# A change to a kernel

A Trainium2 kernel in Tile for eight cores. Each change is traced through the code before it is run; then its result is given, and at the end why.

## The inputs

From the reference program:

~~~python
kernel_name = 'mk_macaron_d1_jaxref_r8_2dfe1f'
_drawn_inputs = setup_float32
def setup_float32(seed: int=0):
    np.random.seed(seed)
    _w = jnp.asarray
    def _L0_attn_setup():
        import jax, jax.numpy as jnp
        import numpy as np
        HEADS = 16
        DIM_HEAD = 64
        SEG = 64
        THETA = 10000.0
        NEG_INF = -1e+30
        def _rotate_half(t):
            t2 = t.reshape(*t.shape[:-1], t.shape[-1] // 2, 2)
            return jnp.stack((-t2[..., 1], t2[..., 0]), axis=-1).reshape(t.shape)
        key = jax.random.key(0)
        ks = jax.random.split(key, 4)
        b, n, d = (2, 512, 128)
        dim_inner = HEADS * DIM_HEAD
        seq = jax.random.normal(ks[0], (b, n, d), dtype=jnp.float32)
        g_norm = jnp.ones((d,), dtype=jnp.float32)
        W_qkv = jax.random.normal(ks[1], (d, 3 * dim_inner), dtype=jnp.float32) * d ** (-0.5)
        W_out = jax.random.normal(ks[2], (dim_inner, d), dtype=jnp.float32) * dim_inner ** (-0.5)
        pm = jax.random.normal(ks[3], (2, HEADS, 16, DIM_HEAD), dtype=jnp.float32) * 0.02
        return {'seq': seq, 'g_norm': g_norm, 'W_qkv': W_qkv, 'W_out': W_out, 'pm': pm}
    _L0_attn_in = _L0_attn_setup()
    def _L0_ffn_setup():
        import jax, jax.numpy as jnp
        import numpy as np
        D_MODEL = 128
        N_EXPERTS = 8
        TOP_K = 2
        HIDDEN = 4 * D_MODEL
        key = jax.random.key(0)
        ks = jax.random.split(key, 6)
        B, S = (2, 256)
        x = jax.random.normal(ks[0], (B, S, D_MODEL), dtype=jnp.float32)
        shared_w1 = jax.random.normal(ks[1], (HIDDEN, D_MODEL), dtype=jnp.float32) * 0.02
        shared_w2 = jax.random.normal(ks[2], (D_MODEL, HIDDEN), dtype=jnp.float32) * 0.02
        experts_w1 = jax.random.normal(ks[3], (N_EXPERTS, HIDDEN, D_MODEL), dtype=jnp.float32) * 0.02
        experts_w2 = jax.random.normal(ks[4], (N_EXPERTS, D_MODEL, HIDDEN), dtype=jnp.float32) * 0.02
        gate_w = jax.random.normal(ks[5], (N_EXPERTS, D_MODEL), dtype=jnp.float32) * 0.02
        return {'x': x, 'shared_w1': shared_w1, 'shared_w2': shared_w2, 'experts_w1': experts_w1, 'experts_w2': experts_w2, 'gate_w': gate_w}
    _L0_ffn_in = _L0_ffn_setup()
    _d = {'L0_attn_seq': _L0_attn_in['seq'], 'L0_attn_g_norm': _L0_attn_in['g_norm'], 'L0_attn_W_qkv': _L0_attn_in['W_qkv'], 'L0_attn_W_out': _L0_attn_in['W_out'], 'L0_attn_pm': _L0_attn_in['pm'], 'L0_ffn_shared_w1': _L0_ffn_in['shared_w1'], 'L0_ffn_shared_w2': _L0_ffn_in['shared_w2'], 'L0_ffn_experts_w1': _L0_ffn_in['experts_w1'], 'L0_ffn_experts_w2': _L0_ffn_in['experts_w2'], 'L0_ffn_gate_w': _L0_ffn_in['gate_w']}
    _x0 = _d['L0_attn_seq']
    _d['L0_attn_seq'] = jax.random.normal(jax.random.fold_in(jax.random.key(0), 1), (8, 256, 128), dtype=_x0.dtype)
    del _x0
    return _d
def setup_float32(seed=0):
    import zlib
    import numpy as np
    out = dict(_drawn_inputs(seed))
    spreads = {'L0_attn_g_norm': (1.0, 0.2)}
    factors = {'L0_attn_pm': 31.897}
    for name, (base, spread) in spreads.items():
        noise = np.random.default_rng([zlib.crc32(name.encode()), seed]).standard_normal(out[name].shape)
        drawn = base * np.exp(spread * noise) if base else spread * noise
        out[name] = jnp.asarray(drawn.astype(out[name].dtype))
    for name, factor in factors.items():
        out[name] = (out[name] * factor).astype(out[name].dtype)
    return out
def setup_inputs():
    return {k: jnp.asarray(v).astype(jnp.bfloat16) for k, v in setup_float32(0).items()}
~~~

## The kernel

This version passes the check below.

~~~python
import numpy as np
import ml_dtypes
import concourse.bass as bass
import concourse.tile as tile
from concourse import mybir
BF = mybir.dt.bfloat16
F32 = mybir.dt.float32
AF = mybir.ActivationFunctionType
OP = mybir.AluOpType
AX = mybir.AxisListType
NEG = -1.0e30
BIG = 3.0e38
EPS_LN = 1e-5
EPS_RMS = float(np.finfo(np.float32).eps)
NWARM = 17
EPS_ATT = EPS_RMS * EPS_LN / (1.0 + EPS_RMS)
ALL = [list(range(8))]
def input_shard_spec():
    return {"L0_attn_seq": (("core_a", "core_b", "hbm"), None, None)}
def _consts():
    p = np.arange(128)
    c = p % 32
    t = np.arange(256)
    inv = 1.0 / (np.float32(10000.0) ** (np.arange(0, 64, 2, dtype=np.float32) / np.float32(64)))
    ang = t[None, :].astype(np.float32) * inv[c][:, None]
    cos, sin = np.cos(ang), np.sin(ang)
    i64 = np.arange(64)
    mask = np.where(i64[None, :] <= (p % 64)[:, None], 0.0, NEG)
    maskT = np.zeros((128, 64))
    maskT[64:] = np.where(i64[:, None] <= i64[None, :], 0.0, NEG)
    idd = np.concatenate([np.eye(64)] * 2)
    lsel = np.zeros((128, 4, 2, 64))
    psel = np.zeros((128, 2, 4, 16))
    dlt = np.zeros((128, 4))
    for seg in range(2):
        for h4 in range(4):
            for g in range(4):
                r = 32 * seg + h4 * 4 + g
                lsel[r, h4, seg] = -1.0
                psel[r, seg, h4] = -1.0
                dlt[r, g] = 1.0
    lsel[64:] = np.eye(64)[:, None, None, :]
    rt = np.zeros((128, 4, 64))
    rt[64:] = maskT[64:, None, :]
    hm = np.zeros((128, 8))
    sm = np.zeros((128, 2))
    for r in range(128):
        hm[r, r // 32] = 1.0
        hm[r, 4 + (r // 16) % 4] = 1.0
        sm[r, r // 64] = 1.0
    parts = [("ident", np.eye(128)), ("hm", hm), ("idd", idd), ("dlt", dlt), ("sm", sm), ("mask", mask), ("cos", cos), ("sin", sin),
             ("lsel", lsel.reshape(128, -1)), ("psel", psel.reshape(128, -1)), ("rt", rt.reshape(128, -1)), ("rt1", rt.reshape(128, -1))]
    off, o = {}, 0
    for n, a in parts:
        off[n] = (o, o + a.shape[1])
        o += a.shape[1]
    arr = np.concatenate([a for _, a in parts], axis=1).astype(ml_dtypes.bfloat16)
    return arr, off
def kernel(tc, ins, outs):
    nc = tc.nc
    with tc.tile_pool(name="w", bufs=1) as wp, tc.tile_pool(name="sb", bufs=1) as sb, \
            tc.tile_pool(name="wk", bufs=2) as wk:
        _body(nc, tc, ins, outs, wp, sb, wk)
def _body(nc, tc, ins, outs, wp, sb, wk):
    pp = tc.psum_pool(name="ps", bufs=1)
    ppool = pp.__enter__()
    ps = dict(n=0, h=[], y=[])
    def banks(h=None, y=None, hl="", yl=""):
        ps["h"], ps["y"] = h or ps["h"], y or ps["y"]
        ps["hl"], ps["yl"] = [int(c) for c in hl], [int(c) for c in yl]
    def bank(kind):
        if ps[kind + "l"]:
            return ps[kind + "l"].pop(0)
        ps[kind].append(ps[kind].pop(0))
        return ps[kind][-1]
    banks(hl="020020420420", yl="456" "6745" "67676767453")
    def ptile(shape, dt, b):
        ps["n"] += 1
        return ppool.tile(shape, dt, name=f"ps{ps['n']}", offset=2048 * b)
    def hps():
        return ptile([128, 2, 512], F32, bank("h"))
    def yps(shape=(128, 512), dt=F32):
        return ptile(list(shape), dt, bank("y"))
    arr, off = _consts()
    NA = off["hm"][1]
    cd = nc.inline_tensor(arr, name="kconst")
    xin = ins["L0_attn_seq"][0].rearrange("(c p) d -> p c d", p=128)
    xbf = sb.tile([128, 2, 128], BF, name="xbf")
    nc.sync.dma_start(out=xbf[:], in_=xin)
    warm = wp.tile([128, 256], BF, name="warm")
    nc.vector.memset(warm[:], 0.0)
    tiny = wp.tile([1, 8], F32, name="tiny")
    nc.scalar.activation(tiny[:, 0:1], warm[0:1, 0:1], AF.Silu)
    cst = wp.tile([128, arr.shape[1]], BF, name="cst")
    nc.scalar.dma_start(out=cst[:, 0:NA], in_=cd[:, 0:NA])
    def C(n, rows=slice(0, 128)):
        a, b = off[n]
        return cst[rows, a:b]
    ident = C("ident")
    gw = wp.tile([8, 128], BF, name="gw")
    nc.scalar.dma_start(out=gw[:], in_=ins["L0_ffn_gate_w"][:, :])
    gn = wp.tile([128, 1], BF, name="gn")
    nc.scalar.dma_start(out=gn[:], in_=ins["L0_attn_g_norm"].rearrange("(d o) -> d o", o=1))
    pmk = wp.tile([16, 1024], BF, name="pmk")
    nc.scalar.dma_start(out=pmk[:].rearrange("p (h d) -> p h d", d=64), in_=ins["L0_attn_pm"][0].rearrange("h p d -> p h d"))
    s1n = wp.tile([128, 4, 128], BF, name="s1n")
    nc.scalar.dma_start(out=s1n[:], in_=ins["L0_ffn_shared_w1"].rearrange("(p c) d -> p c d", c=4))
    s2n = wp.tile([128, 512], BF, name="s2n")
    nc.scalar.dma_start(out=s2n[:], in_=ins["L0_ffn_shared_w2"][:, :])
    w1T, w2T = [], []
    w1d = ins["L0_ffn_experts_w1"].rearrange("e h d -> (e h) d")
    w2d = ins["L0_ffn_experts_w2"].rearrange("e d h -> (e d) h")
    pmv = wp.tile([128, 4, 64], BF, name="pmv")
    def pm_loads():
        for s in range(2):
            nc.gpsimd.dma_start(out=pmv[64 * s:64 * s + 64], in_=ins["L0_attn_pm"][1].rearrange("(g h) p d -> (h p) g d", h=4))
    w1t, w2t = [], []
    for lo in range(0, 8, 2):
        w1t.append(wp.tile([128, 1, 1024], BF, name=f"w1_{lo}"))
        w2t.append(wp.tile([128, 4, 256], BF, name=f"w2_{lo}"))
        for r in range(2):
            w1T.append(lambda c, a=w1t[-1], r=r: a[:, 0, r * 512 + c * 128: r * 512 + c * 128 + 128])
            w2T.append(lambda c, b=w2t[-1], r=r: b[:, c, r * 128:(r + 1) * 128])
    for w, k in ((1, 0), (2, 0), (1, 1), (2, 1), (1, 2), (1, 3), (2, 2), (2, 3)):
        if w == 1:
            nc.sync.dma_start_transpose(out=w1t[k][:], in_=w1d[k * 1024:k * 1024 + 1024, :])
        else:
            nc.sync.dma_start_transpose(out=w2t[k][:], in_=w2d[k * 256:k * 256 + 256, :])
    sw1 = wp.tile([128, 4, 128], BF, name="sw1")
    sw2 = wp.tile([128, 4, 128], BF, name="sw2")
    w1T.append(lambda c: sw1[:, c, :])
    w2T.append(lambda c: sw2[:, c, :])
    wq = wp.tile([128, 3072], BF, name="wq")
    nc.sync.dma_start(out=wq[:, 0:2048], in_=ins["L0_attn_W_qkv"][:, 0:2048])
    nc.sync.dma_start(out=cst[:, NA:], in_=cd[:, NA:])
    nc.sync.dma_start(out=wq[:, 2048:3072], in_=ins["L0_attn_W_qkv"][:, 2048:3072])
    wo = wp.tile([128, 8, 128], BF, name="wo")
    nc.sync.dma_start(out=wo[:], in_=ins["L0_attn_W_out"].rearrange("(c p) d -> p c d", p=128))
    mhalf = wp.tile([128, 2], F32, name="mhalf")
    nc.gpsimd.memset(mhalf[:], -0.5)
    mv = wp.tile([128, 2, 8], F32, name="mv")
    nc.gpsimd.memset(mv[:], -BIG)
    lx = wp.tile([128, 2, 16], F32, name="lx")
    nc.gpsimd.memset(lx[:], -BIG)
    lsel, psel = C("lsel").rearrange("p (h j) -> p h j", j=128), C("psel")
    RT = [C(n).rearrange("p (g i) -> p g i", i=64) for n in ("rt", "rt1")]
    m2, vaug = [], []
    for T in range(2):
        c = wp.tile([128, 32], BF, name=f"m2_{T}")
        nc.gpsimd.memset(c[:], 0.0)
        m2.append(c)
        c = wp.tile([128, 16, 65], BF, name=f"vaug{T}")
        nc.gpsimd.memset(c[:, :, 64:65], 1.0)
        vaug.append(c)
    gwT = wp.tile([128, 8], BF, name="gwT")
    def ln_stats(xts, eps):
        n = len(xts)
        mvv = wk.tile([128, 2, 2], F32, name="bnag", tag="bnag")
        sts = []
        for xt in xts:
            st = wk.tile([128, 6], F32, name="bnst", tag="bnst")
            nc.vector.bn_stats(st[:], xt)
            sts.append(st)
        for i in range(n):
            nc.vector.bn_aggr(mvv[:, i], sts[i][:])
        rs = wk.tile([128, 2], F32, name="rs", tag="rs")
        nc.vector.tensor_scalar(mvv[:, 0:n, 1], mvv[:, 0:n, 1], scalar1=eps, scalar2=None, op0=OP.add)
        nc.gpsimd.tensor_tensor(rs[:, 0:n], mvv[:, 0:n, 1], mhalf[:, 0:n], OP.pow)
        return [(mvv[:, i], rs[:, i:i + 1]) for i in range(n)]
    def ln_xn(xt, mr):
        xn = wk.tile([128, 128], BF, name="xn", tag="xn")
        nc.vector.tensor_scalar(xn[:], xt, scalar1=mr[0][:, 0:1], scalar2=mr[1], op0=OP.subtract, op1=OP.mult)
        return xn
    def ln_tr(xn, big=False):
        if big:
            tp = hps()[:, 0, 0:64].bitcast(BF)
        else:
            tp = yps((128, 128), BF)[:]
        nc.tensor.transpose(tp, xn[:], ident)
        return tp
    def ln_evac(dst, tp, scale=None):
        if scale is None:
            nc.vector.tensor_copy(dst, tp)
        else:
            nc.vector.tensor_scalar(dst, tp, scalar1=scale, scalar2=None, op0=OP.mult)
    def gate_pe(xnTs):
        lp = yps()
        for i, x in enumerate(xnTs):
            nc.tensor.matmul(lp[:, i * 8:i * 8 + 8], x, gwT[:], start=True, stop=True, skip_group_check=True)
        return lp
    def gating(lp, Ts):
        n, t0 = len(Ts), Ts[0]
        L = lx[:, t0:t0 + n]
        nc.vector.tensor_copy(L[:, :, 0:8], lp[:, 0:8 * n].rearrange("p (n e) -> p n e", e=8))
        yield
        m8 = wk.tile([128, 2, 8], F32, name="m8", tag="m8")
        for i in range(n):
            nc.vector.max(m8[:, i], L[:, i, 0:8])
        d = wk.tile([128, 2], F32, name="gd", tag="gd")
        nc.gpsimd.tensor_tensor(d[:, 0:n], m8[:, 0:n, 0], m8[:, 0:n, 1], OP.subtract)
        w = wk.tile([128, 2, 8], F32, name="gw2", tag="gw2")
        for i in range(n):
            nc.gpsimd.tensor_scalar(w[:, i], L[:, i, 0:8], scalar1=m8[:, i, 0:1], scalar2=2.0, op0=OP.is_ge, op1=OP.mult)
        nc.gpsimd.tensor_scalar(w[:, 0:n], w[:, 0:n], scalar1=-1.0, scalar2=None, op0=OP.add)
        yield
        nc.vector.tensor_copy(mv[:, t0:t0 + n, 0:2], m8[:, 0:n, 0:2])
        yield
        L2 = wk.tile([128, 2, 16], F32, name="L2", tag="L2")
        for i in range(n):
            nc.vector.match_replace(out=L2[:, i], in_to_replace=mv[:, t0 + i], in_values=L[:, i], imm_value=BIG)
        q = wk.tile([128, 2, 8], F32, name="gq", tag="gq")
        nc.gpsimd.tensor_scalar(q[:, 0:n], L2[:, 0:n, 0:8], scalar1=1.0e38, scalar2=0.25, op0=OP.is_ge, op1=OP.mult)
        nc.gpsimd.tensor_tensor(w[:, 0:n], w[:, 0:n], q[:, 0:n], OP.mult)
        yield
        th = wk.tile([128, 2], F32, name="gp", tag="gp")
        nc.scalar.activation(th[:, 0:n], d[:, 0:n], AF.Tanh, scale=0.5)
        yield
        gt = wk.tile([128, 2, 8], F32, name="gt", tag="gt", bufs=3)
        for i in range(n):
            nc.vector.scalar_tensor_tensor(gt[:, i], w[:, i], th[:, i:i + 1], q[:, i], op0=OP.mult, op1=OP.add)
            gts[Ts[i]] = gt[:, i]
        yield
    def steps(g, n):
        for _ in range(n):
            next(g)
    GROUPS = [(0, 1), (2, 3), (8,), (4, 5), (6, 7)]
    def ffn_h(xnT, es, parts=1):
        n = 4 * len(es)
        hs = wk.tile([128, 8, 128], BF, name="hs", tag="hs", bufs=7)
        if parts == 1:
            hvs = [hps()[:].rearrange("p a (b t) -> p (a b) t", t=128)]
        else:
            b = bank("h")
            hvs = [ptile([128, 4, 128], F32, b + k)[:] for k in range(2)]
        m = n // parts
        for k, hv in enumerate(hvs):
            for i in range(m):
                j = k * m + i
                nc.tensor.matmul(hv[:, i, :], w1T[es[j // 4]](j % 4), xnT, start=True, stop=True)
            nc.scalar.activation(hs[:, k * m:k * m + m], hv[:, 0:m], AF.Silu)
        return hs
    def ffn_y(hs, es, gtf, src, acc, last=None, defer=None, accb=None):
        yp = yps()
        for k, e in enumerate(es):
            for c in range(4):
                nc.tensor.matmul(yp[:, k * 128:(k + 1) * 128], hs[:, k * 4 + c, :], w2T[e](c), start=(k == 0 and c == 0),
                                 stop=True, skip_group_check=True)
        def add(k, e):
            gt = gtf() if callable(gtf) else gtf
            y = yp[:, k * 128:(k + 1) * 128]
            if accb is not None and e % 2:
                if e == 1:
                    nc.vector.tensor_scalar(accb, y, scalar1=gt[:, e:e + 1], scalar2=None, op0=OP.mult)
                else:
                    nc.vector.scalar_tensor_tensor(accb, y, gt[:, e:e + 1], accb, op0=OP.mult, op1=OP.add)
                return
            if accb is not None and e == 8:
                nc.vector.scalar_tensor_tensor(acc, y, 0.5, acc, op0=OP.mult, op1=OP.add)
                nc.vector.tensor_tensor(last, acc, accb, OP.add)
                return
            o = last if (last is not None and e == es[-1]) else acc
            nc.vector.scalar_tensor_tensor(o, y, 0.5 if e == 8 else gt[:, e:e + 1], src if e == 0 else acc, op0=OP.mult, op1=OP.add)
        for k, e in enumerate(es):
            if defer is None:
                add(k, e)
            else:
                defer.append(lambda k=k, e=e: add(k, e))
    hmf = wp.tile([128, 8], F32, name="hmf")
    gnf = wp.tile([128, 1], F32, name="gnf")
    pk = wp.tile([128, 4, 2, 16], BF, name="pk")
    pkb = wp.tile([128, 8, 4, 16], BF, name="pkb")
    pmvb = wp.tile([128, 4, 4, 65], BF, name="pmvb")
    QK = [wp.tile([128, 4, 4, 2, 80], BF, name=f"QK{T}") for T in range(2)]
    pkv = pk[:].rearrange("p g e k -> p (g e) k")
    def consts0():
        pps = yps()
        for g in range(4):
            for e in range(2):
                nc.tensor.matmul(pps[:, (g * 2 + e) * 16:(g * 2 + e) * 16 + 16], pmk[:, g * 256 + e: (g + 1) * 256: 2],
                                 C("ident", slice(0, 16))[:, 0:16], start=True, stop=True)
        nc.vector.tensor_copy(pk[:].rearrange("p a b c -> p (a b c)"), pps[:, 0:128])
        nc.vector.tensor_copy(hmf[:], C("hm"))
    def consts1():
        pm_loads()
        for T in range(2):
            for s in range(2):
                nc.gpsimd.tensor_copy(QK[T][:, :, 2:4, s, 64:80], pk[:])
        for k in range(4):
            nc.gpsimd.tensor_copy(pmvb[:, k, :, 64], hmf[:, 4:8])
    def consts2():
        nc.vector.tensor_scalar(gnf[:], gn[:], scalar1=float((1.0 + EPS_RMS) ** -0.5), scalar2=None, op0=OP.mult)
        for h in range(4):
            nc.vector.tensor_scalar(pkb[:, :, h, :], pkv, scalar1=hmf[:, h:h + 1], scalar2=None, op0=OP.mult)
    def consts3(x, eng):
        eng.tensor_scalar(pmvb[:, :, x, 0:64], pmv[:], scalar1=hmf[:, 4 + x:5 + x], scalar2=None, op0=OP.mult)
    every = [sb.tile([128, 8, 128], BF, name=f"every{T}") for T in range(2)]
    o = outs[0].rearrange("r (c a b) d -> c r a (b d)", c=2, a=16)
    x3, x3b = ([sb.tile([128, 128], F32, name=f"x3{n}_{T}") for T in range(2)] for n in "ab")
    xfT = [sb.tile([128, 128], BF, name=f"xfT_{T}") for T in range(2)]
    yo = [sb.tile([128, 128], BF, name=f"yo{T}") for T in range(2)]
    xaT = [sb.tile([128, 128], BF, name=f"xaT{T}") for T in range(2)]
    x2 = [sb.tile([128, 128], F32, name=f"x2_{T}") for T in range(2)]
    st8 = [dict() for _ in range(2)]
    def qk_pe(T, u, split=False):
        if split:
            hvs = [yps()[:].rearrange("p (b t) -> p b t", t=128) for _ in range(2)]
        else:
            hp = hps()
            hvs = [hp[:, k].rearrange("p (b t) -> p b t", t=128) for k in range(2)]
        qs = wk.tile([128, 8, 128], BF, name="qs", tag="qs", bufs=3)
        st8[T]["qs", u] = qs
        for w in range(2):
            ra = wk.tile([128, 8, 128], BF, name=f"r{w}", tag=f"r{w}")
            st8[T]["r", u, w] = ra
        for k in range(2):
            g = 2 * u + k
            for j, (base, e) in enumerate(((0, 0), (0, 1), (1024, 0), (1024, 1))):
                nc.tensor.matmul(hvs[k][:, j, :], wq[:, base + g * 256 + e: base + (g + 1) * 256: 2], xaT[T][:], start=True, stop=True)
            if split:
                nc.scalar.copy(qs[:, 4 * k:4 * k + 4], hvs[k])
        if not split:
            nc.scalar.copy(qs[:], hp[:].rearrange("p a (b t) -> p (a b) t", t=128))
    def rope_mul(T, u, w, eng=None, part=(0, 8)):
        a, b = part
        cs = C(("cos", "sin")[w])[:, T * 128:(T + 1) * 128].unsqueeze(1).to_broadcast([128, b - a, 128])
        (eng or nc.vector).tensor_tensor(st8[T]["r", u, w][:, a:b], st8[T]["qs", u][:, a:b], cs, OP.mult)
    def rope_add(T, u, w, eng):
        dst = QK[T][:, 2 * u:2 * u + 2].rearrange("p g j s k -> p (g j) s k")[:, :, :, 0:64]
        a, b = (st8[T]["r", u, i][:].rearrange("p j (s k) -> p j s k", k=64) for i in range(2))
        eng.tensor_tensor(dst[:, w::2], a[:, w::2], b[:, 1 - w::2], OP.add if w else OP.subtract)
    def v_pe(T):
        for n in range(2):
            yp = yps()
            nc.tensor.matmul(yp[:], xaT[T][:], wq[:, 2048 + n * 512: 2048 + (n + 1) * 512], start=True, stop=True)
            nc.scalar.copy(vaug[T][:, 8 * n:8 * n + 8, 0:64], yp[:].rearrange("p (b d) -> p b d", d=64))
    def hd(pair, h4):
        return pair[h4 // 2][:, h4 % 2]
    def s_mask(T):
        pr = [hps(), hps()]
        st8[T]["s"] = pr
        for h4 in range(4):
            Sv = hd(pr, h4)[:, 0:320].rearrange("p (g k) -> p g k", k=80)
            nc.tensor.matmul(Sv[:, :, 0:64], ident, C("mask").unsqueeze(1).to_broadcast([128, 4, 64]), start=True, stop=True, skip_group_check=True)
    def s_main(T, u):
        pr = st8[T]["s"]
        for g in (2 * u, 2 * u + 1):
            for e in range(2):
                for h4 in range(4):
                    r = slice(32 * h4, 32 * h4 + 32)
                    Sv = hd(pr, h4)[:, 0:320].rearrange("p (g k) -> p g k", k=80)
                    for s in range(2):
                        nc.tensor.matmul(Sv[s * 64:s * 64 + 64, g, :], QK[T][r, g, e, s, 0:64], QK[T][r, g, 2 + e, s, :],
                                         start=False, stop=True, skip_group_check=True, tile_position=(32 * h4, 64 * s))
    def s_max(T, i):
        nc.vector.tensor_reduce(m2[T][:, 8 * i:8 * i + 8], st8[T]["s"][i][:, :, 0:320].rearrange("p a (g k) -> p a g k", k=80), AX.X, OP.max)
    def m_t(T):
        mt = yps()
        for s in range(2):
            nc.tensor.matmul(mt[32 * s:32 * s + 32, 0:64], m2[T][64 * s:64 * s + 64], C("idd")[64 * s:64 * s + 64], start=True, stop=True,
                             skip_group_check=True, tile_position=(64 * s, 32 * s))
        nc.vector.tensor_tensor(RT[T][0:64], mt[0:64, 0:64].unsqueeze(1).to_broadcast([64, 4, 64]),
                                C("dlt", slice(0, 64)).unsqueeze(2).to_broadcast([64, 4, 64]), OP.mult)
    def st_pk(T):
        avt = yps()
        st8[T]["ta"] = avt
        for g in range(4):
            for e in range(2):
                for s in range(2):
                    nc.tensor.matmul(avt[64 * s:64 * s + 64, g * 64:(g + 1) * 64], pkb[:, 2 * g + e].rearrange("p a b -> p (a b)"), QK[T][:, g, e, s, 0:64],
                                     start=(g == 0 and e == 0), stop=True, skip_group_check=True, tile_position=(0, 64 * s))
    def st_main(T, i):
        hp = hps()
        st8[T]["t", i] = hp
        for g in range(4):
            for e in range(2):
                for k in range(2):
                    r = slice(64 * i + 32 * k, 64 * i + 32 * k + 32)
                    for s in range(2):
                        nc.tensor.matmul(hp[s * 64:s * 64 + 64, k, g * 64:(g + 1) * 64], QK[T][r, g, 2 + e, s, 0:64], QK[T][r, g, e, s, 0:64],
                                         start=(g == 0 and e == 0), stop=True, skip_group_check=True, tile_position=(64 * i + 32 * k, 64 * s))
    def st_sub(T):
        nc.tensor.matmul(st8[T]["ta"][:, 0:256], psel, RT[T], start=False, stop=True, skip_group_check=True)
        for h4 in range(4):
            nc.tensor.matmul(st8[T]["t", h4 // 2][:, h4 % 2, 0:256], lsel[:, h4], RT[T], start=False, stop=True, skip_group_check=True)
    def exps(T):
        ex = wk.tile([128, 4, 256], BF, name="at", tag="at")
        apm = wk.tile([128, 256], BF, name="apm", tag="apm")
        nc.scalar.activation(apm[:], st8[T]["ta"][:, 0:256], AF.Exp, scale=0.125)
        for k in range(2):
            for i in range(2):
                nc.scalar.activation(ex[:, 2 * i:2 * i + 2, k * 128:k * 128 + 128], st8[T]["t", i][:, :, k * 128:k * 128 + 128], AF.Exp, scale=0.125)
        st8[T]["e"] = (ex, apm)
    def av_pe(T, i):
        ex, apm = st8[T]["e"]
        hp = hps()
        st8[T]["av", i] = hp
        for k in range(2):
            g = 2 * i + k
            for s in range(2):
                nc.tensor.matmul(hp[s * 64:s * 64 + 64, k, 0:260], apm[64 * s:64 * s + 64, g * 64:(g + 1) * 64],
                                 pmvb[64 * s:64 * s + 64, g].rearrange("p a b -> p (a b)"), start=True, stop=True,
                                 skip_group_check=True, tile_position=(64 * s, 64 * s))
        for k in range(2):
            g = 2 * i + k
            for h4 in range(4):
                for s in range(2):
                    nc.tensor.matmul(hp[s * 64:s * 64 + 64, k, h4 * 65:(h4 + 1) * 65], ex[s * 64:s * 64 + 64, h4, g * 64:(g + 1) * 64],
                                     vaug[T][s * 64:s * 64 + 64, 4 * g + h4, :], start=False, stop=True,
                                     skip_group_check=True, tile_position=(64 * s, 64 * s))
    def o_norm(T, gp):
        O = wk.tile([128, 8, 64], BF, name="O", tag="O", bufs=4)
        st8[T]["O", gp] = O
        v4 = st8[T]["av", gp][:, :, 0:260].rearrange("p a (h d) -> p a h d", d=65)
        rc = wk.tile([128, 2, 4], F32, name="rc", tag="rc")
        nc.vector.reciprocal(rc[:], v4[:, :, :, 64])
        nc.vector.tensor_tensor(O[:].rearrange("p (a h) d -> p a h d", h=4), v4[:, :, :, 0:64],
                                rc[:].unsqueeze(3).to_broadcast([128, 2, 4, 64]), OP.mult)
    def o_t(T, hf, eng=None):
        tp = yps((128, 4, 128), BF)
        ot = wk.tile([128, 4, 128], BF, name="ot", tag="ot", bufs=4)
        st8[T]["ot", hf] = ot
        Of = st8[T]["O", hf][:].rearrange("p g d -> p (g d)")
        for c in range(4):
            nc.tensor.transpose(tp[:, c, :], Of[:, c * 128:(c + 1) * 128], ident)
        if eng is None:
            nc.scalar.copy(ot[:], tp[:])
        else:
            eng.tensor_copy(ot[:], tp[:])
    def w_out(T, half):
        if half == 0:
            st8[T]["wp"] = yps()
        for c in range(4 * half, 4 * half + 4):
            nc.tensor.matmul(st8[T]["wp"][:, 0:128], st8[T]["ot", half][:, c % 4, :], wo[:, c, :], start=(c == 0), stop=(c == 7))
    def fill(n, w=256, dst=None, st=False):
        if dst is None:
            st = True
            dst = yps()[:, 0:w]
        for _ in range(n):
            nc.tensor.matmul(dst, warm[:, 0:128], warm[:, 0:w], start=st, stop=True, skip_group_check=True)
    E = mybir.EngineType
    gts = [None, None]
    x1 = [sb.tile([128, 128], F32, name=f"x1_{T}") for T in range(2)]
    xnT = [sb.tile([128, 128], BF, name=f"xnT_{T}") for T in range(2)]
    with tc.manual_schedule(engines={E.PE, E.Activation, E.DVE, E.Pool}):
        fill(16)
        mr = [ln_stats([xbf[:, T, :]], EPS_LN)[0] for T in range(2)]
        hq = [[], []]
        dfr = []
        def y1(T, k, defer=False):
            ffn_y(*hq[T][k], gts[T], xbf[:, T, :], x1[T][:], defer=dfr if defer else None)
        def h1(T, k):
            hq[T].append((ffn_h(xnT[T][:], GROUPS[k]), GROUPS[k]))
        gps = yps()
        nc.tensor.matmul(gps[:, 0:8], gw[:, :], C("ident", slice(0, 8))[:, 0:8], start=True, stop=True)
        xn = ln_xn(xbf[:, 0, :], mr[0])
        tp = ln_tr(xn, True)
        nc.vector.tensor_copy(gwT[:], gps[:, 0:8])
        ln_evac(xnT[0][:], tp)
        fill(4, 128)
        xn = ln_xn(xbf[:, 1, :], mr[1])
        h1(0, 0)
        ln_evac(xnT[1][:], ln_tr(xn, True))
        consts0()
        lps = gate_pe([xnT[T][:] for T in range(2)])
        ga = gating(lps, [0, 1])
        steps(ga, 3)
        h1(1, 0)
        swp = []
        for nat in (lambda c: s1n[:, c, :], lambda c: s2n[:, c::4]):
            tp = yps((128, 4, 128), BF)
            for c in range(4):
                nc.tensor.transpose(tp[:, c, :], nat(c), ident)
            swp.append(tp)
        nc.vector.tensor_copy(sw1[:], swp[0][:])
        steps(ga, 2)
        nc.vector.tensor_copy(sw2[:], swp[1][:])
        steps(ga, 1)
        h1(0, 1)
        h1(1, 1)
        y1(0, 0)
        h1(0, 2)
        y1(1, 0)
        h1(0, 3)
        y1(0, 1)
        consts1()
        consts2()
        h1(0, 4)
        h1(1, 2)
        y1(0, 2)
        y1(0, 3)
        h1(1, 3)
        y1(0, 4)
        mr0, = ln_stats([x1[0][:]], EPS_ATT)
        h1(1, 4)
        nc.scalar.activation(tiny[:, 1:2], hq[1][4][0][0:1, 7, 0:1], AF.Exp)
        y1(1, 1)
        y1(1, 2)
        xn0 = ln_xn(x1[0][:], mr0)
        dfr = []
        y1(1, 3, True)
        y1(1, 4, True)
        tp0 = ln_tr(xn0)
        dfr[0]()
        ln_evac(xaT[0][:], tp0, gnf[:, 0:1])
        for f in dfr[1:]:
            f()
        banks(hl="0204220" "4206" "20" "46" "0202020202", yl="67" "4" "76" "7" "6" "67" "4" "5" "6" "4" "7" "2" "4" "5" "6" "7" "4" "5" "6" "7" "4" "7" "5",
              h=[2, 0], y=[6, 7, 4, 5])
        mvv = wk.tile([128, 2, 2], F32, name="bnag", tag="bnag")
        st = wk.tile([128, 6], F32, name="bnst", tag="bnst")
        rs = wk.tile([128, 2], F32, name="rs", tag="rs")
        nc.vector.bn_stats(st[:], x1[1][:])
        qk_pe(0, 0, split=True)
        qk_pe(0, 1)
        spare = ptile([128, 256], F32, 5)
        fill(3, dst=spare[:], st=True)
        rope_mul(0, 0, 0, part=(0, 4))
        nc.vector.bn_aggr(mvv[:, 0], st[:])
        rope_mul(0, 0, 1, part=(0, 4))
        nc.vector.tensor_scalar(mvv[:, 0:1, 1], mvv[:, 0:1, 1], scalar1=EPS_ATT, scalar2=None, op0=OP.add)
        nc.gpsimd.tensor_tensor(rs[:, 0:1], mvv[:, 0:1, 1], mhalf[:, 0:1], OP.pow)
        rope_mul(0, 0, 0, part=(4, 8))
        rope_mul(0, 0, 1, part=(4, 8))
        xn1 = ln_xn(x1[1][:], (mvv[:, 0], rs[:, 0:1]))
        fill(2, dst=spare[:], st=True)
        tp1 = ln_tr(xn1)
        fill(3, dst=spare[:], st=True)
        nc.scalar.activation(xaT[1][:], tp1, AF.Copy, scale=gnf[:, 0:1])
        rope_add(0, 0, 0, nc.gpsimd)
        rope_add(0, 0, 1, nc.vector)
        qk_pe(1, 0)
        s_mask(0)
        v_pe(0)
        rope_mul(0, 1, 0)
        rope_mul(0, 1, 1)
        rope_mul(1, 0, 1, eng=nc.gpsimd)
        rope_add(0, 1, 0, nc.vector)
        rope_add(0, 1, 1, nc.vector)
        for k in range(4):
            consts3(k, nc.vector)
        s_main(0, 0)
        fill(3, 192, dst=st8[0]["s"][0][:, 0, 320:512])
        s_main(0, 1)
        qk_pe(1, 1)
        st_pk(0)
        rope_mul(1, 0, 0)
        rope_add(1, 0, 0, nc.gpsimd)
        rope_add(1, 0, 1, nc.gpsimd)
        s_max(0, 0)
        s_max(0, 1)
        st_main(0, 0)
        m_t(0)
        st_main(0, 1)
        st_sub(0)
        exps(0)
        rope_mul(1, 1, 0)
        rope_mul(1, 1, 1)
        rope_add(1, 1, 1, nc.vector)
        rope_add(1, 1, 0, nc.vector)
        v_pe(1)
        av_pe(0, 0)
        s_mask(1)
        s_main(1, 0)
        s_main(1, 1)
        o_norm(0, 0)
        av_pe(0, 1)
        s_max(1, 0)
        o_t(0, 0)
        o_norm(0, 1)
        s_max(1, 1)
        st_main(1, 0)
        st_pk(1)
        o_t(0, 1)
        w_out(0, 0)
        m_t(1)
        st_main(1, 1)
        w_out(0, 1)
        st_sub(1)
        nc.vector.tensor_tensor(x2[0][:], st8[0]["wp"][:, 0:128], x1[0][:], OP.add)
        exps(1)
        nc.scalar.activation(tiny[:, 2:3], st8[1]["e"][0][0:1, 3, 255:256], AF.Silu)
        mr0, = ln_stats([x2[0][:]], EPS_LN)
        xn0 = ln_xn(x2[0][:], mr0)
        ccm = tc.collective(replica_groups=ALL, shared_outs=[every[0][:], every[1][:]], sems=2)
        cc = ccm.__enter__()
        hq = [[], []]
        LATE = [(0, 1), (2, 3), (4, 5), (6, 7), (8,)]
        def h2(T, k, parts=1):
            hq[T].append((ffn_h(xfT[T][:], LATE[k], parts), LATE[k]))
        def y2(T, k, defer=None):
            ffn_y(*hq[T][k], lambda: gts[T], x2[T][:], x3[T][:], last=yo[T][:] if k == 4 else None, defer=defer, accb=x3b[T][:])
        dy = []
        def flush(n=100):
            for f in dy[:n]:
                f()
            del dy[:n]
        av_pe(1, 0)
        av_pe(1, 1)
        tp0 = ln_tr(xn0)
        ln_evac(xfT[0][:], tp0)
        o_norm(1, 0)
        h2(0, 0, 2)
        o_norm(1, 1)
        h2(0, 1)
        o_t(1, 0, nc.vector)
        o_t(1, 1, nc.vector)
        lp = gate_pe([xfT[0][:]])
        ga = gating(lp, [0])
        steps(ga, 3)
        h2(0, 2)
        w_out(1, 0)
        steps(ga, 2)
        w_out(1, 1)
        nc.vector.tensor_tensor(x2[1][:], st8[1]["wp"][:, 0:128], x1[1][:], OP.add)
        mr1, = ln_stats([x2[1][:]], EPS_LN)
        steps(ga, 1)
        h2(0, 3)
        y2(0, 0, dy)
        h2(0, 4)
        flush(2)
        xn1 = ln_xn(x2[1][:], mr1)
        y2(0, 1, dy)
        flush(1)
        y2(0, 2, dy)
        tp1 = ln_tr(xn1)
        ln_evac(xfT[1][:], tp1)
        y2(0, 3, dy)
        lp = gate_pe([xfT[1][:]])
        h2(1, 0, 2)
        ga = gating(lp, [1])
        for _ in range(4):
            steps(ga, 1)
            flush(1)
        steps(ga, 1)
        h2(1, 1)
        flush(1)
        steps(ga, 1)
        flush()
        y2(0, 4)
        inc0 = cc.remote_dma_broadcast_einops(every[0][:], yo[0][:], remote_sem=cc.sems[0], repeat="R (a b) f -> S (R a) b f", sizes=dict(a=16))
        h2(1, 2)
        y2(1, 0)
        h2(1, 3)
        y2(1, 1)
        h2(1, 4)
        y2(1, 2)
        y2(1, 3)
        y2(1, 4)
        inc1 = cc.remote_dma_broadcast_einops(every[1][:], yo[1][:], remote_sem=cc.sems[1], repeat="R (a b) f -> S (R a) b f", sizes=dict(a=16))
        cc.wait_inc(cc.sems[0], inc0, acquire=[every[0][:]])
        nc.sync.dma_start(out=o[0], in_=every[0][:].rearrange("q b f -> q (b f)"))
        cc.wait_inc(cc.sems[1], inc1, acquire=[every[1][:]])
        nc.sync.dma_start(out=o[1], in_=every[1][:].rearrange("q b f -> q (b f)"))
        ccm.__exit__(None, None, None)
        pp.__exit__(None, None, None)
~~~

## The check

Each version is built for the chip and then run in the instruction-level simulator with its race detector on. The run must end, and the outputs must be finite and agree with the reference within bounds. A version can fail by a data race, a semaphore race, a deadlock, NaN or inf, wrong values, a read of memory that it has not written, or a refusal by the build. The simulator fills memory that was never written with NaN and refuses most reads of bytes that still belong to an earlier tile. Tile gives a tile its slot at its first write; tiles of one tag take their slots in the order in which the code first writes them, while other ready work may be reordered; a deadlock over slots is found when the kernel is built.

## Change 1, to the kernel above

~~~diff
--- before.py
+++ after.py
@@ -504,7 +504,7 @@
         ln_evac(xaT[0][:], tp0, gnf[:, 0:1])
         for f in dfr[1:]:
             f()
-        banks(hl="0204220" "4206" "20" "46" "0202020202", yl="67" "4" "76" "7" "6" "67" "4" "5" "6" "4" "7" "2" "4" "5" "6" "7" "4" "5" "6" "7" "4" "7" "5",
+        banks(hl="0204220" "4206" "20" "46" "0202020202", yl="67" "67" "2" "7" "6" "67" "4" "5" "6" "4" "7" "2" "4" "5" "6" "7" "4" "5" "6" "7" "4" "7" "5",
               h=[2, 0], y=[6, 7, 4, 5])
         mvv = wk.tile([128, 2, 2], F32, name="bnag", tag="bnag")
         st = wk.tile([128, 6], F32, name="bnst", tag="bnst")
@@ -512,8 +512,10 @@
         nc.vector.bn_stats(st[:], x1[1][:])
         qk_pe(0, 0, split=True)
         qk_pe(0, 1)
-        spare = ptile([128, 256], F32, 5)
-        fill(3, dst=spare[:], st=True)
+        v_pe(0)
+        spare = ptile([128, 256], F32, 3)
+        fill(2, dst=spare[:], st=True)
+        s_mask(0)
         rope_mul(0, 0, 0, part=(0, 4))
         nc.vector.bn_aggr(mvv[:, 0], st[:])
         rope_mul(0, 0, 1, part=(0, 4))
@@ -529,25 +531,23 @@
         rope_add(0, 0, 0, nc.gpsimd)
         rope_add(0, 0, 1, nc.vector)
         qk_pe(1, 0)
-        s_mask(0)
-        v_pe(0)
         rope_mul(0, 1, 0)
         rope_mul(0, 1, 1)
         rope_mul(1, 0, 1, eng=nc.gpsimd)
         rope_add(0, 1, 0, nc.vector)
         rope_add(0, 1, 1, nc.vector)
-        for k in range(4):
-            consts3(k, nc.vector)
+        rope_mul(1, 0, 0)
         s_main(0, 0)
         fill(3, 192, dst=st8[0]["s"][0][:, 0, 320:512])
         s_main(0, 1)
         qk_pe(1, 1)
         st_pk(0)
-        rope_mul(1, 0, 0)
         rope_add(1, 0, 0, nc.gpsimd)
         rope_add(1, 0, 1, nc.gpsimd)
         s_max(0, 0)
         s_max(0, 1)
+        for k in range(4):
+            consts3(k, nc.vector)
         st_main(0, 0)
         m_t(0)
         st_main(0, 1)
~~~

### Trace

1. Hunks in order.
 - The `banks(...)` line: `hl` keeps "0204220"…; `yl` changes its second and third groups from "4" "76" to "67" "2".
 - `v_pe(0)` and `s_mask(0)` move up, right after `qk_pe(0, 1)`. `spare` goes from PSUM bank 5 to bank 3, and its first fill from 3 to 2.
 - The old `s_mask(0)` and `v_pe(0)` calls after `qk_pe(1, 0)` go away. `rope_mul(1, 0, 0)` moves before `s_main(0, 0)`.
 - The `consts3` loop moves after `s_max(0, 1)`.

2. The y list, popped in the new call order. `qk_pe(0, 0, split=True)` pops 6, 7. `v_pe(0)` pops 6, 7. `ln_tr(xn1)` pops 2. `st_pk(0)` pops 7, `m_t(0)` pops 6, `v_pe(1)` pops 6, 7. The group sizes match the calls, and the list is consistent from `st_pk(0)` on.
 Does `v_pe(0)` in banks 6 and 7 collide with the q/k halves? Their only readers are the two `nc.scalar.copy(qs[...], hvs[k])`, which stand earlier on ScalarE and depend only on earlier matmuls. TensorE waits for them and goes on.

3. The h list, popped in the new call order. `qk_pe(0, 1)` pops 0 (banks 0 and 1). The next caller of `hps()` used to be `qk_pe(1, 0)`, taking 2, with `s_mask(0)` then taking 0 and 4. Now the next caller is `s_mask(0)`: `pr = [hps(), hps()]` pops 2 and 0. So pr[0] covers banks 2 and 3, and pr[1] covers banks 0 and 1. `qk_pe(1, 0)` then pops 4, `qk_pe(1, 1)` pops 2, `st_main(0, 0)` pops 2, `st_main(0, 1)` pops 0. Nothing in the diff reorders `hl`, and `bank` pops strictly from the front.

4. Question: does pr[0] in banks 2 and 3 meet `spare`? `spare = ptile([128, 256], F32, 3)` stands at byte offset 6144, that is bank 3. pr[0] is [128, 2, 512] F32, 4096 bytes from offset 4096, so bytes 4096 to 8191: it contains `spare`.
 The TensorE order in the code is: `fill(2, dst=spare[:], st=True)`, the four mask matmuls of `s_mask(0)`, then after the rope lines `fill(2, dst=spare[:], st=True)`, `ln_tr(xn1)`, `fill(3, dst=spare[:], st=True)`.
 `spare` therefore has accessors after the first write of pr[0]. A tile is released only after all its accessors. The first mask matmul (h4 = 0, pr[0], bank 2) needs the bytes of `spare` released, and the release needs five later matmuls on the same engine.

5. Could the later fills be issued ahead of the mask matmuls? `tc.manual_schedule(engines={E.PE, ...})` names TensorE, so its order is the written one. The Trainium skill's TensorE page says matmuls start and complete in program order; only weight loads are pulled ahead. The fills cannot overtake, so the wait has no way out: mask matmul → release of `spare` → fill → mask matmul.

6. A second place, independent of `spare`: `tp1 = ln_tr(xn1)` takes bank 2, also inside pr[0]. Its first write needs pr[0] released, whose accessors include `s_main(0, 0)`, `s_main(0, 1)` and `s_max(0, 0)`. `s_main` is behind that transpose on TensorE, and `qk_pe(1, 0)` even needs `xaT[1]`, copied from `tp1`. This is another cycle, so moving `spare` alone would not free the schedule.

7. `qk_pe(1, 1)` also takes banks 2 and 3, before `s_max(0, 0)` in the text. Is it a third cycle? `s_max(0, 0)` needs only `s_main`, earlier on TensorE, and VectorE work from tiles already produced. TensorE would stall and then continue, so this one is only a delay. pr[1] in bank 0 needs the ScalarE copy of `qk_pe(0, 1)`, which precedes it: closed.

8. The remaining moves. `rope_mul(1, 0, 0)` reads `qs` of (1, 0), written by the ScalarE copy inside `qk_pe(1, 0)`, which stands earlier, and its `r0` tile is allocated there; nothing it needs lies later. `consts3` writes `pmvb[:, :, x, 0:64]`, whose first reader is `av_pe(0, 0)`, later than the new place. Both close on those lines.

9. Weighing: the y list and the bank of `spare` fit an h order of 0, then 0 and 4, then 2, but `hl` still gives 2 and 0 to `s_mask(0)`. Both cycles are certain on any schedule that keeps TensorE's order, and the first one met is the mask matmul waiting for `spare`. The forecast is a deadlock over PSUM slots, expected when the kernel is built; a refusal of the later access to `spare` is the less likely form.

Verdict before the run: it deadlocks (chance of passing: 3 in 100).

### Result

The version deadlocked.

~~~text
concourse.bass_interp.DeadlockException: Deadlock detected!
Tile ps37_559 (needed by I-561, InstMatmult from kernel.py::343) is waiting for a slot of tag 'offset=4096 bytes=4096 bufs=1 align_bytes=32' of pool 'ps' (bufs=1); live tiles on the bytes of that tag's free slots: ps36_556.
If tiles on the same bytes must be live at the same time, give one of them other bytes, for example with offset= or a larger ring window.
Core 0, ins I-562, InstMatmult from kernel.py::343 deadlocked waiting for instruction I-561, InstMatmult from kernel.py::343 to start in instruction I-562
Core 0, ins I-563, InstMatmult from kernel.py::343 deadlocked waiting for instruction I-562, InstMatmult from kernel.py::343 to start in instruction I-563
Core 0, ins I-574, InstMatmult from kernel.py::439 deadlocked waiting for instruction I-564, InstMatmult from kernel.py::343 to start in instruction I-574
Core 0, ins I-575, InstMatmult from kernel.py::439 deadlocked waiting for instruction I-574, InstMatmult from kernel.py::439 to start in instruction I-575
Core 0, ins I-577, InstMatmult from kernel.py::179 deadlocked waiting for instruction I-561, InstMatmult from kernel.py::343 to start in instruction I-577
Core 0, ins I-577, InstMatmult from kernel.py::179 deadlocked waiting for instruction I-575, InstMatmult from kernel.py::439 to start in instruction I-577
Core 0, ins I-578, InstMatmult from kernel.py::439 deadlocked waiting for instruction I-577, InstMatmult from kernel.py::179 to start in instruction I-578
Core 0, ins I-578, InstMatmult from kernel.py::439 deadlocked waiting for instruction I-575, InstMatmult from kernel.py::439 to start in instruction I-578
Core 0, ins I-579, InstMatmult from kernel.py::439 deadlocked waiting for instruction I-578, InstMatmult from kernels/tile_own_0
~~~

## Trying a fix

Step 4 found it: ps37_559 is `pr[0]` of `s_mask(0)` at offset 4096, first written by I-561; ps36_556 is `spare`, kept live by later fills. Step 6's cycle, through I-577, has the same root: `hl` kept the old call order and needs "0042220".

~~~diff
--- before.py
+++ after.py
@@ -505,5 +505,5 @@
         for f in dfr[1:]:
             f()
-        banks(hl="0204220" "4206" "20" "46" "0202020202", yl="67" "67" "2" "7" "6" "67" "4" "5" "6" "4" "7" "2" "4" "5" "6" "7" "4" "5" "6" "7" "4" "7" "5",
+        banks(hl="0042220" "4206" "20" "46" "0202020202", yl="67" "67" "2" "7" "6" "67" "4" "5" "6" "4" "7" "2" "4" "5" "6" "7" "4" "5" "6" "7" "4" "7" "5",
               h=[2, 0], y=[6, 7, 4, 5])
         mvv = wk.tile([128, 2, 2], F32, name="bnag", tag="bnag")
~~~

`s_mask(0)` takes 0 and 4, whose last readers, the `qk_pe(0, 1)` copy and the deferred adds, stand earlier. `qk_pe(1, 0)` takes 2, after the last fill of `spare` and the copy of `tp1`. The list keeps its length, and `qk_pe(1, 1)`, `st_main(0, 0)` and `st_main(0, 1)` keep 2, 2 and 0. The risk is a second wait among the moved calls; the bank and `wk` orders recounted show none, so a pass is likely. Chance of passing: 92 in 100.

The patched version passed the check.

The run confirms that the reordered `hl` clears the deadlock, with `v_pe(0)`, `s_mask(0)`, `spare`, `rope_mul(1, 0, 0)` and the `consts3` loop all where the change put them. It proves none of these moves alone, and the patched version was not run on a chip. The patch cures the fault for the check: it adds no instruction and no explicit dependency, only assigns other banks, and gives up no part of the change.

## Why change 1 failed

The rule, from the message: a tile cannot take bytes on which another tile is still live. The wait never ends when the live tile's remaining accessors are written behind the waiting instruction on the same in-order engine.

Before the change `spare` was in bank 5 and pr[1] of `s_mask(0)` covered banks 4 and 5, so those two overlapped as well. `s_mask(0)` was written after the last fill on `spare`, and so the wait could end.

On a chip. The build stops while the instructions are being ordered, so no program exists and nothing reaches a chip.

The trace in hindsight. Steps 3 to 5 decided it, and they hold: the h pops, the byte overlap of pr[0] with `spare`, and the written TensorE order.

Step 6's second cycle, `tp1` in bank 2 inside pr[0], follows from the code. The message shows I-577 waiting for I-561 and I-575, which fits it but does not isolate that cycle; no run had it without the cycle over `spare`. The patched version has neither, since its `s_mask(0)` takes banks 0, 1, 4 and 5. Step 5 took written order from the name `manual_schedule`, whose body is not printed; the chained waits agree.

To carry over. When calls that pop banks from a hand-written list change order, re-pop the whole list in the new order. Then check that each new tile's byte range holds no earlier tile with an accessor that can run only after the new tile's first write, such as one written later on the same in-order engine.
